# A change to a kernel

A Trainium2 kernel in raw Bass. Each change is traced through the code before it is run; then its result is given, and at the end why.

## The inputs

From the reference program:

~~~python
kernel_name = 'mk_early_fusion_d1_tok_img1024_r4_230333'
~~~

The reference program's inputs, by name, type and shape:

~~~text
x: float32 [64, 3, 96, 96]
txt: float32 [64, 32, 256]
L0_tok_W_lin: float32 [256, 768]
L0_tok_b_lin: float32 [256]
L0_tok_class_token: float32 [1, 1, 256]
L0_tok_position_embeddings: float32 [1, 37, 256]
L0_attn_W_dq: float32 [256, 64]
L0_attn_W_uq: float32 [64, 256]
L0_attn_q_ln_g: float32 [64]
L0_attn_q_ln_b: float32 [64]
L0_attn_W_dkv: float32 [256, 64]
L0_attn_W_ukv: float32 [64, 512]
L0_attn_kv_ln_g: float32 [64]
L0_attn_kv_ln_b: float32 [64]
L0_attn_W_o: float32 [256, 256]
L0_ffn_w12: float32 [8, 1024, 256]
L0_ffn_w3: float32 [8, 256, 512]
L0_ffn_gate_w: float32 [8, 256]
~~~

## The kernel

This version passes the check below. Parts that the changes do not touch are left out, as marked.

~~~python
import concourse.bass as bass
from concourse import mybir
from contextlib import ExitStack
P = 128
BATCH, IMG, TXT = 64, 36, 32
S = 1 + IMG + TXT
TOKENS = BATCH * S
TOKEN_TILES = -(-TOKENS // P)
PADDED = TOKEN_TILES * P
D = 256
F = 768
FK = F // P
DK = D // P
IMG_TOKENS = BATCH * IMG
PER_TILE = P // IMG
EMB = PER_TILE * IMG
IMG_TILES = -(-BATCH // PER_TILE)
HEADS, DH = 16, 16
GROUPS = 4
UNITS = HEADS // GROUPS
PAIR = 2 * S
PROJ = D // 4
E = 8
TOP = 2
HID = 512
HK = HID // P
TILES = (TOKENS * TOP - E) // P + E
SLOTS = TILES * P
REC = D + 4
REC_ID, REC_SLOT, REC_P1, REC_P2 = D, D + 1, D + 2, D + 3
OUT_ROWS = TOKENS + P
EPS = 1e-5
MASKED = -1e30
def build(nc, patches, txt, w_lin, b_lin, cls, pos, w_down, gamma, beta, w_uq, w_ukv, w_o, w12, w3, gate, out):
    fp32 = mybir.dt.float32
    i32 = mybir.dt.int32
    ALU = mybir.AluOpType
    ACT = mybir.ActivationFunctionType
    AX = mybir.AxisListType
    h_rows = nc.dram_tensor("h_rows", [PADDED, D], fp32, kind="Internal").ap()
    slot_rows = nc.dram_tensor("slot_rows", [SLOTS, REC], fp32, kind="Internal").ap()
    ctx = ExitStack()
    with ctx:
        sems = {}
        def sem(name):
            sems[name] = ctx.enter_context(nc.semaphore(name))
            return sems[name]
        def sb(stack, name, shape, dt=fp32):
            return stack.enter_context(nc.sbuf_tensor(name, shape, dt))
        def ps(stack, name, shape, dt=fp32):
            return stack.enter_context(nc.psum_tensor(name, shape, dt))
        rows = sb(ctx, "rows", [P, TOKEN_TILES, REC])
        scores_all = sb(ctx, "scores_all", [P, TOKEN_TILES, E])
        ident = sb(ctx, "ident", [P, P])
        consts_ready = sem("consts_ready")
        pads_cleared = sem("pads_cleared")
        until_gate(nc, sb, ps, sem, locals())
        route_and_experts(nc, ctx, sb, ps, sem, locals())
def until_gate(nc, sb, ps, sem, env):
    with ExitStack() as ctx:
        w_down_sb = sb(ctx, "w_down_sb", [P, DK, P])
        gamma_sb = sb(ctx, "gamma_sb", [P, 1])
        beta_sb = sb(ctx, "beta_sb", [P, 1])
        w_qk = sb(ctx, "w_qk", [P, UNITS, P])
        w_v = sb(ctx, "w_v", [P, D])
        w_o_sb = sb(ctx, "w_o_sb", [P, DK, D])
        gate_sb = sb(ctx, "gate_sb", [P, DK, E])
        minus_half = sb(ctx, "minus_half", [P, 2])
        c_t = sb(ctx, "c_t", [P, PADDED])
        o_t = sb(ctx, "o_t", [P, DK, PADDED])
        k_diag = sb(ctx, "k_diag", [P, UNITS, GROUPS, PAIR])
        v_sb = [sb(ctx, f"v_sb{n}", [S, HEADS, DH + 1]) for n in range(2)]
        env = {**env, **locals()}
        embed(nc, sb, ps, sem, env)
        compress(nc, sb, ps, sem, env)
        attention(nc, sb, ps, sem, env)
        output(nc, sb, ps, sem, env)
def after(eng, semaphore, value):
    if not (isinstance(value, int) and value <= 0):
        eng.wait_ge(semaphore, value)
def run_steps(eng, body, head, end, total):
    def peeled(n, count):
        body(n, n % 2, lambda k: 0 <= n - k < count)
    for n in range(head):
        peeled(n, total)
    with eng.Fori(0, (end - head) // 2) as i:
        for j in range(2):
            body(i * 2 + (head + j), (head + j) % 2, lambda k: True)
    return peeled
def parity_count(unit, s, par):
    return 16 * unit * (s // 2 + 1) if isinstance(s, int) else (s - par + 2) * (8 * unit)
def row_of(rows, t):
    if isinstance(t, int):
        return rows[:, t, 0:D]
    return rows[:, bass.ds(t, 1), 0:D].rearrange("p a d -> p (a d)")
def embed(nc, sb, ps, sem, env):
    ALU = env["ALU"]
    patches, txt, h_rows, slot_rows, ident = (env[n] for n in ("patches", "txt", "h_rows", "slot_rows", "ident"))
    w_down_sb, gamma_sb, beta_sb, w_qk, w_v, w_o_sb, gate_sb, minus_half, o_t, k_diag, v_sb = (
        env[n] for n in ("w_down_sb", "gamma_sb", "beta_sb", "w_qk", "w_v", "w_o_sb", "gate_sb", "minus_half",
                         "o_t", "k_diag", "v_sb"))
    out, consts_ready, pads_cleared = env["out"], env["consts_ready"], env["pads_cleared"]
    by_batch = h_rows[0:TOKENS, :].rearrange("(b s) d -> b s d", s=S)
    with ExitStack() as ctx:
        w_lin_sb = sb(ctx, "w_lin_sb", [P, FK, D])
        patch_sb = [sb(ctx, f"patch_sb{n}", [P, FK, EMB]) for n in range(2)]
        emb_sb = [sb(ctx, f"emb_sb{n}", [EMB, D]) for n in range(2)]
        base_sb = sb(ctx, "base_sb", [EMB, D])
        img_pos_sb = sb(ctx, "img_pos_sb", [EMB, D])
        cls_sb = sb(ctx, "cls_sb", [BATCH, D])
        cls_pos_sb = sb(ctx, "cls_pos_sb", [BATCH, D])
        zero_rows = sb(ctx, "zero_rows", [P, REC])
        ps_emb = [ps(ctx, f"ps_emb{n}", [P, 512])[0:EMB, 0:D] for n in range(2)]
        patch_in = [sem(f"patch_in{n}") for n in range(2)]
        w_lin_in, small_in, base_in = sem("w_lin_in"), sem("small_in"), sem("base_in")
        emb_mm, emb_added = sem("emb_mm"), sem("emb_added")
        emb_stored = [sem(f"emb_stored{n}") for n in range(2)]
        base_ready, rows_laid, zeros_made = sem("base_ready"), sem("rows_laid"), sem("zeros_made")
        SMALL = 8
        block = ctx.enter_context(nc.Block())
        def batches(t):
            return min(PER_TILE, BATCH - t * PER_TILE)
        @block.sync
        def _(sp):
            sp.dma_start(w_lin_sb[:, :, :], env["w_lin"].rearrange("(k p) d -> p k d", p=P)).then_inc(w_lin_in, 16)
            for t in range(IMG_TILES):
                n = batches(t) * IMG
                if t >= 2:
                    sp.wait_ge(emb_mm, t - 1)
                sp.dma_start(patch_sb[t % 2][:, :, 0:n],
                             patches[:, t * EMB:t * EMB + n].rearrange("(k p) n -> p k n", p=P)
                             ).then_inc(patch_in[t % 2], 16)
                if t == 1:
                    sp.dma_start(w_down_sb[:, :, :],
                                 env["w_down"].rearrange("(k p) d -> p k d", p=P)).then_inc(small_in, 16)
                    sp.dma_start(gamma_sb[:, :], env["gamma"]).then_inc(small_in, 16)
                    sp.dma_start(beta_sb[:, :], env["beta"]).then_inc(small_in, 16)
                    sp.wait_ge(zeros_made, 1)
                    spread = w_qk[:, :, :].rearrange("p u (g d) -> p (u g) d", g=GROUPS)
                    sp.dma_start(spread[0:PROJ, :, 0:DH],
                                 env["w_uq"].rearrange("p (h d) -> p h d", d=DH)).then_inc(small_in, 16)
                    sp.dma_start(spread[PROJ:P, :, 0:DH],
                                 env["w_ukv"][:, 0:D].rearrange("p (h d) -> p h d", d=DH)).then_inc(small_in, 16)
                    sp.dma_start(w_v[PROJ:P, :], env["w_ukv"][:, D:2 * D]).then_inc(small_in, 16)
                    sp.dma_start(w_o_sb[:, :, :],
                                 env["w_o"].rearrange("(k p) d -> p k d", p=P)).then_inc(small_in, 16)
                    sp.dma_start(gate_sb[:, :, :],
                                 env["gate"].rearrange("(k p) e -> p k e", p=P)).then_inc(small_in, 16)
            sp.wait_ge(small_in, 16 * SMALL)
        @block.gpsimd
        def _(pool):
            pool.memset(w_qk[:, :, :], 0.0).then_inc(zeros_made, 1)
            pool.memset(zero_rows[:, :], 0.0).then_inc(zeros_made, 1)
            pool.memset(minus_half[:, :], -0.5).then_inc(consts_ready, 1)
            for n in range(2):
                pool.memset(v_sb[n][:, :, :], 1.0).then_inc(consts_ready, 1)
            pool.memset(k_diag[:, :, :, :], 0.0).then_inc(consts_ready, 1)
            pool.memset(o_t[:, :, TOKENS:PADDED], 0.0).then_inc(consts_ready, 1)
            pool.memset(ident[:, :], 0.0).then_inc(consts_ready, 1)
            pool.wait_ge(consts_ready, 6)
            pool.affine_select(out=ident[:, :], in_=ident[:, :], compare_op=ALU.not_equal, fill=1.0, base=0,
                               pattern=[[-1, P]], channel_multiplier=1).then_inc(consts_ready, 1)
            pool.wait_ge(zeros_made, 2)
            for t in range(0, TILES, 4):
                pool.dma_start(slot_rows[t * P:(t + 4) * P, :].rearrange("(n p) c -> p n c", p=P),
                               zero_rows[:, :].unsqueeze(1).to_broadcast([P, 4, REC])).then_inc(pads_cleared, 16)
            pool.dma_start(out[PADDED:OUT_ROWS, :], zero_rows[0:OUT_ROWS - PADDED, 0:D]).then_inc(pads_cleared, 16)
            pool.dma_start(h_rows[TOKENS:PADDED, :], zero_rows[0:PADDED - TOKENS, 0:D]).then_inc(pads_cleared, 16)
            pool.wait_ge(pads_cleared, 16 * (TILES // 4 + 2))
        @block.scalar
        def _(act):
            act.dma_start(base_sb[:, :], env["b_lin"].to_broadcast([EMB, D])).then_inc(base_in, 16)
            for n in range(PER_TILE):
                act.dma_start(img_pos_sb[n * IMG:(n + 1) * IMG, :], env["pos"][1:1 + IMG, :]).then_inc(base_in, 16)
            act.dma_start(cls_sb[:, :], env["cls"].to_broadcast([BATCH, D])).then_inc(base_in, 16)
            act.dma_start(cls_pos_sb[:, :], env["pos"][0:1, :].to_broadcast([BATCH, D])).then_inc(base_in, 16)
            act.dma_start(by_batch[:, 1 + IMG:S, :], txt.rearrange("(b t) d -> b t d", t=TXT)).then_inc(rows_laid, 16)
            act.wait_ge(base_ready, 2)
            act.dma_start(by_batch[:, 0, :], cls_sb[:, :]).then_inc(rows_laid, 16)
            for t in range(IMG_TILES):
                act.wait_ge(emb_added, t + 1)
                for n in range(batches(t)):
                    act.dma_start(by_batch[t * PER_TILE + n, 1:1 + IMG, :],
                                  emb_sb[t % 2][n * IMG:(n + 1) * IMG, :]).then_inc(emb_stored[t % 2], 16)
            act.wait_ge(rows_laid, 32)
            for n in range(2):
                act.wait_ge(emb_stored[n], 16 * sum(batches(t) for t in range(n, IMG_TILES, 2)))
        @block.vector
        def _(dve):
            dve.wait_ge(base_in, 16 * (PER_TILE + 3))
            dve.tensor_tensor(base_sb[:, :], base_sb[:, :], img_pos_sb[:, :], ALU.add).then_inc(base_ready, 1)
            dve.tensor_tensor(cls_sb[:, :], cls_sb[:, :], cls_pos_sb[:, :], ALU.add).then_inc(base_ready, 1)
            dve.wait_ge(base_ready, 2)
            for t in range(IMG_TILES):
                n = batches(t) * IMG
                dve.wait_ge(emb_mm, t + 1)
                if t >= 2:
                    dve.wait_ge(emb_stored[t % 2], 16 * PER_TILE * (t // 2))
                dve.tensor_tensor(emb_sb[t % 2][0:n, :], ps_emb[t % 2][0:n, :], base_sb[0:n, :],
                                  ALU.add).then_inc(emb_added, 1)
        @block.tensor
        def _(pe):
            pe.wait_ge(w_lin_in, 16)
            for t in range(IMG_TILES):
                n = batches(t) * IMG
                pe.wait_ge(patch_in[t % 2], 16 * (t // 2 + 1))
                if t >= 2:
                    pe.wait_ge(emb_added, t - 1)
                for k in range(FK):
                    mm = pe.matmul(ps_emb[t % 2][0:n, :], patch_sb[t % 2][:, k, 0:n], w_lin_sb[:, k, :],
                                   start=(k == 0), stop=(k == FK - 1))
                mm.then_inc(emb_mm, 1)
def compress(nc, sb, ps, sem, env):
    ALU, ACT = env["ALU"], env["ACT"]
    h_rows, rows, ident, minus_half, w_down_sb, gamma_sb, beta_sb, c_t = (
        env[n] for n in ("h_rows", "rows", "ident", "minus_half", "w_down_sb", "gamma_sb", "beta_sb", "c_t"))
    with ExitStack() as ctx:
        stats1 = sb(ctx, "stats1", [P, 6])
        mv1 = sb(ctx, "mv1", [P, 2])
        rstd1 = sb(ctx, "rstd1", [P, 1])
        h_in = [sb(ctx, f"h_in{n}", [P, D]) for n in range(2)]
        xn = [sb(ctx, f"xn{n}", [P, D]) for n in range(2)]
        xn_t = [sb(ctx, f"xn_t{n}", [P, DK, P]) for n in range(2)]
        stats_c = sb(ctx, "stats_c", [P, 2, 6])
        mv_c = sb(ctx, "mv_c", [P, 2, 2])
        rstd_c = sb(ctx, "rstd_c", [P, 2])
        cn = [sb(ctx, f"cn{n}", [P, P]) for n in range(2)]
        ps_xt = [ps(ctx, f"ps_xt{n}", [P, 512])[:, 0:D].rearrange("p (k s) -> p k s", k=DK) for n in range(2)]
        ps_down = [ps(ctx, f"ps_down{n}", [P, 512])[:, 0:P] for n in range(2)]
        ps_ct = [ps(ctx, f"ps_ct{n}", [P, 512])[:, 0:P] for n in range(2)]
# ... lines 231 to 238 left out
        N = TOKEN_TILES
        HEAD, ALL = 5, N + 3
        END = HEAD + (N - HEAD) // 2 * 2
        block = ctx.enter_context(nc.Block())
        def run(eng, body):
            peeled = run_steps(eng, body, HEAD, END, N)
            for s in range(END, ALL):
                peeled(s, N)
        @block.sync
        def _(sp):
            def body(s, par, active):
                if active(0):
                    after(sp, xn_ready, s - 1)
                    after(sp, h_kept, s - 1)
                    src = h_rows[s * P:(s + 1) * P, :] if isinstance(s, int) else h_rows[bass.ds(s * P, P), :]
                    sp.dma_start(h_in[par][:, :], src).then_inc(loaded[par], 16)
            run(sp, body)
        @block.gpsimd
        def _(pool):
            def body(s, par, active):
                if active(0):
                    pool.wait_ge(mv1_done, s + 1)
                    after(pool, xn_ready, s)
                    pool.tensor_tensor(rstd1[:, :], mv1[:, 1:2], minus_half[:, 0:1], ALU.pow).then_inc(rstd1_done, 1)
                if active(2):
                    pool.wait_ge(mv_c_done, s - 1)
                    after(pool, cn_ready, s - 2)
                    pool.tensor_tensor(rstd_c[:, :], mv_c[:, :, 1], minus_half[:, :], ALU.pow).then_inc(rstd_c_done, 1)
                if active(0):
                    pool.wait_ge(rstd1_done, s + 1)
                    pool.tensor_copy(row_of(rows, s), h_in[par][:, :]).then_inc(h_kept, 1)
            run(pool, body)
        @block.scalar
        def _(act):
            def body(s, par, active):
                if active(3):
                    act.wait_ge(ct_done, s - 2)
                    b = s - 3
                    dst = c_t[:, b * P:(b + 1) * P] if isinstance(b, int) else c_t[:, bass.ds(b * P, P)]
                    act.activation(dst, ps_ct[1 - par], ACT.Identity, bias=beta_sb[:, 0:1],
                                   scale=gamma_sb[:, 0:1]).then_inc(ct_copied, 1)
                if active(1):
                    act.wait_ge(xt_done, s)
                    after(act, down_done, s - 2)
                    act.activation(xn_t[1 - par][:, :, :], ps_xt[1 - par], ACT.Copy).then_inc(xt_copied, 1)
            run(act, body)
        @block.tensor
        def _(pe):
            def body(s, par, active):
                if active(2):
                    pe.wait_ge(xt_copied, s - 1)
                    after(pe, cn_ready, s - 3)
                    for k in range(DK):
                        mm = pe.matmul(ps_down[par], xn_t[par][:, k, :], w_down_sb[:, k, :], start=(k == 0),
                                       stop=(k == DK - 1))
                    mm.then_inc(down_done, 1)
                if active(3):
                    pe.wait_ge(cn_ready, s - 2)
                    after(pe, ct_copied, s - 4)
                    pe.transpose(ps_ct[1 - par], cn[1 - par][:, :], ident[:, :]).then_inc(ct_done, 1)
                if active(1):
                    pe.wait_ge(xn_ready, s)
                    after(pe, xt_copied, s - 2)
                    for k in range(DK):
                        mm = pe.transpose(ps_xt[1 - par][:, k, :], xn[1 - par][:, k * P:(k + 1) * P], ident[:, :])
                    mm.then_inc(xt_done, 1)
            run(pe, body)
        @block.vector
        def _(dve):
            def body(s, par, active):
                if active(1):
                    dve.wait_ge(rstd1_done, s)
                    after(dve, xt_done, s - 2)
                    dve.tensor_scalar(xn[1 - par][:, :], h_in[1 - par][:, :], mv1[:, 0:1], rstd1[:, 0:1], ALU.subtract,
                                      ALU.mult).then_inc(xn_ready, 1)
                if active(3):
                    dve.wait_ge(rstd_c_done, s - 2)
                    after(dve, ct_done, s - 4)
                    for n in range(2):
                        last = dve.tensor_scalar(cn[1 - par][:, n * PROJ:(n + 1) * PROJ],
                                                 ps_down[1 - par][:, n * PROJ:(n + 1) * PROJ], mv_c[:, n, 0:1],
                                                 rstd_c[:, n:n + 1], ALU.subtract, ALU.mult)
                    last.then_inc(cn_ready, 1)
                if active(0):
                    dve.wait_ge(loaded[par], parity_count(1, s, par))
                    dve.bn_stats(stats1[:, :], h_in[par][:, :]).then_inc(stats1_done, 1)
                if active(2):
                    dve.wait_ge(down_done, s - 1)
                    dve.bn_stats(stats_c[:, 0, :], ps_down[par][:, 0:PROJ])
                if active(0):
                    dve.wait_ge(stats1_done, s + 1)
                if active(2):
                    dve.bn_stats(stats_c[:, 1, :], ps_down[par][:, PROJ:P]).then_inc(stats_c_done, 1)
                if active(0):
                    dve.bn_aggr(mv1[:, :], stats1[:, :]).then_inc(aggr1, 1)
                    dve.wait_ge(aggr1, s + 1)
                if active(2):
                    dve.wait_ge(stats_c_done, s - 1)
                if active(0):
                    dve.tensor_scalar(mv1[:, 1:2], mv1[:, 1:2], EPS, None, ALU.add).then_inc(mv1_done, 1)
                if active(2):
                    for n in range(2):
                        stat = dve.bn_aggr(mv_c[:, n, :], stats_c[:, n, :])
                    stat.then_inc(aggr_c, 1)
                    dve.wait_ge(aggr_c, s - 1)
                    dve.tensor_scalar(mv_c[:, :, 1], mv_c[:, :, 1], EPS, None, ALU.add).then_inc(mv_c_done, 1)
            run(dve, body)
def attention(nc, sb, ps, sem, env):
    ALU, ACT, AX = env["ALU"], env["ACT"], env["AX"]
    w_qk, w_v, c_t, o_t, k_diag, v_sb, ident = (
        env[n] for n in ("w_qk", "w_v", "c_t", "o_t", "k_diag", "v_sb", "ident"))
    with ExitStack() as ctx:
        c_pair = sb(ctx, "c_pair", [P, PAIR])
        q_t = sb(ctx, "q_t", [P, UNITS, PAIR])
        scores = [sb(ctx, f"scores{n}", [S, HEADS, S]) for n in range(2)]
        probs = [sb(ctx, f"probs{n}", [S, HEADS, S]) for n in range(2)]
        zeros_out = sb(ctx, "zeros_out", [S, HEADS, S])
        row_max = sb(ctx, "row_max", [S, HEADS])
        p_t = [sb(ctx, f"p_t{n}", [S, GROUPS * S]) for n in range(2)]
        inv_sum = sb(ctx, "inv_sum", [S, HEADS])
        o_norm = sb(ctx, "o_norm", [S, HEADS, DH])
        ps_scores = ps(ctx, "ps_scores", [P, UNITS, 512])
        ps_pt = [ps(ctx, f"ps_pt{n}", [P, 512]) for n in range(2)]
        ps_out = ps(ctx, "ps_out", [P, 512])
        ps_mixed = ps(ctx, "ps_mixed", [P, 512])
        ps_o = ps_out[0:S, 0:HEADS * (DH + 1)].rearrange("p (h d) -> p h d", h=HEADS)
        ps_v = ps_mixed[0:S, 0:D]
        ps_ot = ps_mixed[:, D:D + DK * S].rearrange("p (k s) -> p k s", k=DK)
        pair_ready = sem("pair_ready")
        qk_done, qk_copied = sem("qk_done"), sem("qk_copied")
        v_done, v_copied = sem("v_done"), sem("v_copied")
        scores_done, scores_copied, causal_done = sem("scores_done"), sem("scores_copied"), sem("causal_done")
        zero_marked, zero_masked, max_done, shifted, exp_done = (
            sem("zero_marked"), sem("zero_masked"), sem("max_done"), sem("shifted"), sem("exp_done"))
        pt_done, pt_copied, pv_unit = sem("pt_done"), sem("pt_copied"), sem("pv_unit")
        inv_done, o_ready, ot_done, ot_copied = sem("inv_done"), sem("o_ready"), sem("ot_done"), sem("ot_copied")
        HEAD, END, ALL = 6, BATCH, BATCH + 4
        block = ctx.enter_context(nc.Block())
        def run(eng, body):
            peeled = run_steps(eng, body, HEAD, END, BATCH)
            for s in range(END, ALL):
                peeled(s, BATCH)
        @block.gpsimd
        def _(pool):
            masked = pool.to_reg(MASKED)
            def body(s, par, active):
                if active(0) and par == 0:
                    after(pool, v_done, s)
                    src = c_t[:, s * S:s * S + PAIR] if isinstance(s, int) else c_t[:, bass.ds(s * S, PAIR)]
                    pool.tensor_copy(c_pair[:, :], src).then_inc(pair_ready, 2)
                if active(1):
                    copied = s if isinstance(s, int) else pool.to_reg(s)
                    pool.wait_ge(env["consts_ready"], 7)
                    pool.wait_ge(scores_copied, copied)
                    sc = scores[1 - par]
                    pool.affine_select(out=sc[:, :, :], in_=sc[:, :, :], compare_op=ALU.is_ge, fill=masked, base=0,
                                       pattern=[[0, HEADS], [-1, S]], channel_multiplier=1).then_inc(causal_done, 1)
            run(pool, body)
        @block.scalar
        def _(act):
            def body(s, par, active):
                if active(1):
                    act.wait_ge(scores_done, s)
                    after(act, shifted, s - 2)
                    act.activation(scores[1 - par][:, :, :].rearrange("p (u g) s -> p u (g s)", u=UNITS),
                                   ps_scores[0:S, :, 0:GROUPS * S], ACT.Copy).then_inc(scores_copied, 1)
                if active(4):
                    b = s - 4
                    act.wait_ge(ot_done, s - 3)
                    dst = o_t[:, :, b * S:(b + 1) * S] if isinstance(b, int) else o_t[:, :, bass.ds(b * S, S)]
                    act.activation(dst, ps_ot, ACT.Copy).then_inc(ot_copied, 1)
                def copy_turned(u):
                    n = (s - 3) * UNITS + u
                    act.wait_ge(pt_done, n + 1)
                    after(act, pv_unit, n - 1)
                    act.activation(p_t[u % 2][:, :], ps_pt[u % 2][0:S, 0:GROUPS * S], ACT.Copy).then_inc(pt_copied, 1)
                if active(3):
                    for u in range(UNITS):
                        copy_turned(u)
                if active(0) and par == 0:
                    act.wait_ge(qk_done, s + 2)
                    act.activation(q_t[:, :, :].rearrange("p (a u) s -> p a (u s)", a=2), ps_scores[:, 0:2, 0:2 * PAIR],
                                   ACT.Copy)
                    for g in range(GROUPS):
                        part = slice(32 * g, 32 * g + 32)
                        copy = act.activation(k_diag[part, :, g, :].rearrange("p (a u) s -> p a u s", a=2),
                                              ps_scores[part, 2:4, 0:2 * PAIR].rearrange("p a (u s) -> p a u s", u=2),
                                              ACT.Copy)
                    copy.then_inc(qk_copied, 2)
                if active(1):
                    act.wait_ge(v_done, s)
                    after(act, pv_unit, (s - 2) * UNITS)
                    act.activation(v_sb[1 - par][:, :, 0:DH], ps_v.rearrange("p (h d) -> p h d", h=HEADS),
                                   ACT.Copy).then_inc(v_copied, 1)
                if active(2):
                    act.wait_ge(shifted, s - 1)
                    act.activation(probs[par][:, :, :], probs[par][:, :, :], ACT.Exp,
                                   scale=float(DH) ** -0.5).then_inc(exp_done, 1)
            run(act, body)
        @block.tensor
        def _(pe):
            def body(s, par, active):
                if active(1):
                    pe.wait_ge(qk_copied, s + par)
                    after(pe, scores_copied, s - 1)
                    at = (1 - par) * S
                    for u in range(UNITS):
                        mm = pe.matmul(ps_scores[0:S, u, 0:GROUPS * S], q_t[:, u, at:at + S],
                                       k_diag[:, u, :, at:at + S], start=True, stop=True)
                    mm.then_inc(scores_done, 1)
                if active(4):
                    pe.wait_ge(o_ready, s - 3)
                    after(pe, v_copied, min(s - 1, BATCH) if isinstance(s, int) else s - 1)
                    for k in range(DK):
                        mm = pe.transpose(ps_ot[:, k, :],
                                          o_norm[:, k * (P // DH):(k + 1) * (P // DH), :].rearrange("p h d -> p (h d)"),
                                          ident[0:S, 0:S])
                    mm.then_inc(ot_done, 1)
                def turn(u):
                    n = (s - 3) * UNITS + u
                    if u == 0:
                        pe.wait_ge(exp_done, s - 2)
                    after(pe, pt_copied, n - 1)
                    for g in range(GROUPS):
                        mm = pe.transpose(ps_pt[u % 2][0:S, g * S:(g + 1) * S], probs[1 - par][:, u * GROUPS + g, :],
                                          ident[0:S, 0:S])
                    mm.then_inc(pt_done, 1)
                def times_v(u):
                    n = (s - 3) * UNITS + u
                    if u == 0:
                        pe.wait_ge(v_copied, s - 2)
                        after(pe, o_ready, s - 3)
                    pe.wait_ge(pt_copied, n + 1)
                    for g in range(GROUPS):
                        mm = pe.matmul(ps_o[:, u * GROUPS + g, :], p_t[u % 2][:, g * S:(g + 1) * S],
                                       v_sb[1 - par][:, u * GROUPS + g, :], start=True, stop=True)
                    mm.then_inc(pv_unit, 1)
                if active(3):
                    turn(0)
                    turn(1)
                if active(1):
                    after(pe, v_copied, s - 1)
                    after(pe, ot_copied, s - 3)
                    at = (1 - par) * S
                    pe.matmul(ps_v, c_pair[PROJ:P, at:at + S], w_v[PROJ:P, :], start=True, stop=True).then_inc(v_done, 1)
                if active(3):
                    times_v(0)
                    turn(2)
                    times_v(1)
                    turn(3)
                if active(0) and par == 0:
                    pe.wait_ge(pair_ready, s + 2)
                    after(pe, scores_copied, s)
                    for n, part in ((0, slice(0, PROJ)), (1, slice(PROJ, P))):
                        for u in range(UNITS):
                            mm = pe.matmul(ps_scores[:, 2 * n + u // 2, (u % 2) * PAIR:(u % 2 + 1) * PAIR],
                                           w_qk[part, u, :], c_pair[part, :], start=True, stop=True)
                    mm.then_inc(qk_done, 2)
                if active(3):
                    times_v(2)
                    times_v(3)
            run(pe, body)
        @block.vector
        def _(dve):
            def body(s, par, active):
                if active(4):
                    dve.wait_ge(pv_unit, (s - 3) * UNITS)
                    dve.reciprocal(inv_sum[:, :], ps_o[:, :, DH]).then_inc(inv_done, 1)
                if active(2):
                    dve.wait_ge(causal_done, s - 1)
                    dve.tensor_scalar(zeros_out[:, :, :], scores[par][:, :, :], 0.0, MASKED, ALU.is_equal,
                                      ALU.mult).then_inc(zero_marked, 1)
                if active(4):
                    dve.wait_ge(inv_done, s - 3)
                    after(dve, ot_done, s - 4)
                    dve.tensor_tensor(o_norm[:, :, :], ps_o[:, :, 0:DH],
                                      inv_sum[:, :].unsqueeze(2).to_broadcast([S, HEADS, DH]),
                                      ALU.mult).then_inc(o_ready, 1)
                if active(2):
                    dve.wait_ge(zero_marked, s - 1)
                    dve.tensor_tensor(scores[par][:, :, :], scores[par][:, :, :], zeros_out[:, :, :],
                                      ALU.add).then_inc(zero_masked, 1)
                    dve.wait_ge(zero_masked, s - 1)
                    dve.tensor_reduce(row_max[:, :], scores[par][:, :, :], AX.X, ALU.max).then_inc(max_done, 1)
                    dve.wait_ge(max_done, s - 1)
                    after(dve, pt_done, (s - 3) * UNITS)
                    dve.tensor_tensor(probs[par][:, :, :], scores[par][:, :, :],
                                      row_max[:, :].unsqueeze(2).to_broadcast([S, HEADS, S]),
                                      ALU.subtract).then_inc(shifted, 1)
            run(dve, body)
def output(nc, sb, ps, sem, env):
    ALU, ACT = env["ALU"], env["ACT"]
    out, rows, scores_all, ident, minus_half, w_o_sb, gate_sb, o_t = (
        env[n] for n in ("out", "rows", "scores_all", "ident", "minus_half", "w_o_sb", "gate_sb", "o_t"))
    with ExitStack() as ctx:
        o_tile = [sb(ctx, f"o_tile{n}", [P, DK, P]) for n in range(2)]
        h_out = [sb(ctx, f"h_out{n}", [P, D]) for n in range(2)]
        stats2 = sb(ctx, "stats2", [P, 6])
        mv2 = sb(ctx, "mv2", [P, 2])
        rstd2 = sb(ctx, "rstd2", [P, 1])
        xn2 = [sb(ctx, f"xn2{n}", [P, D]) for n in range(2)]
        xn2_t = [sb(ctx, f"xn2_t{n}", [P, DK, P]) for n in range(2)]
        ps_wo = [ps(ctx, f"ps_wo{n}", [P, 512])[:, 0:D] for n in range(2)]
        ps_x2t = [ps(ctx, f"ps_x2t{n}", [P, 512])[:, 0:D].rearrange("p (k s) -> p k s", k=DK) for n in range(2)]
        ps_gate = [ps(ctx, f"ps_gate{n}", [P, 512])[:, 0:E] for n in range(2)]
        o_ready, wo_done, h_out_ready = sem("o_tile_ready"), sem("wo_done"), sem("h_out_ready")
        h_stored = [sem(f"h_stored{n}") for n in range(2)]
        stats2_done, aggr2, mv2_done, rstd2_done = (
            sem("stats2_done"), sem("aggr2"), sem("mv2_done"), sem("rstd2_done"))
        xn2_ready, row_kept = sem("xn2_ready"), sem("row_kept")
        x2t_done, x2t_copied, gate_done, gate_copied = (
            sem("x2t_done"), sem("x2t_copied"), sem("gate_done"), sem("gate_copied"))
        N = TOKEN_TILES
        HEAD, ALL = 5, N + 3
        END = HEAD + (N - HEAD) // 2 * 2
        block = ctx.enter_context(nc.Block())
        def run(eng, body):
            peeled = run_steps(eng, body, HEAD, END, N)
            for s in range(END, ALL):
                peeled(s, N)
        @block.sync
        def _(sp):
            def body(s, par, active):
                if active(1):
                    sp.wait_ge(h_out_ready, s)
                    b = s - 1
                    dst = out[b * P:(b + 1) * P, :] if isinstance(b, int) else out[bass.ds(b * P, P), :]
                    sp.dma_start(dst, h_out[1 - par][:, :]).then_inc(h_stored[1 - par], 16)
            run(sp, body)
            for n in range(2):
                sp.wait_ge(h_stored[n], 16 * len(range(n, N, 2)))
        @block.gpsimd
        def _(pool):
            def body(s, par, active):
                if active(1):
                    pool.wait_ge(mv2_done, s)
                    after(pool, xn2_ready, s - 1)
                    pool.tensor_tensor(rstd2[:, :], mv2[:, 1:2], minus_half[:, 0:1], ALU.pow).then_inc(rstd2_done, 1)
                if active(2):
                    pool.wait_ge(xn2_ready, s - 1)
                    pool.tensor_copy(row_of(rows, s - 2), xn2[par][:, :]).then_inc(row_kept, 1)
            run(pool, body)
        @block.scalar
        def _(act):
            def body(s, par, active):
                if active(0):
                    after(act, wo_done, s - 1)
                    src = o_t[:, :, s * P:(s + 1) * P] if isinstance(s, int) else o_t[:, :, bass.ds(s * P, P)]
                    act.activation(o_tile[par][:, :, :], src, ACT.Copy).then_inc(o_ready, 1)
                if active(3):
                    act.wait_ge(x2t_done, s - 2)
                    after(act, gate_done, s - 4)
                    act.activation(xn2_t[1 - par][:, :, :], ps_x2t[1 - par], ACT.Copy).then_inc(x2t_copied, 1)
            run(act, body)
        @block.tensor
        def _(pe):
            def body(s, par, active):
                if active(0):
                    pe.wait_ge(o_ready, s + 1)
                    after(pe, h_out_ready, s - 1)
                    for k in range(DK):
                        mm = pe.matmul(ps_wo[par], o_tile[par][:, k, :], w_o_sb[:, k, :], start=(k == 0),
                                       stop=(k == DK - 1))
                    mm.then_inc(wo_done, 1)
                if active(2):
                    pe.wait_ge(xn2_ready, s - 1)
                    after(pe, x2t_copied, s - 3)
                    for k in range(DK):
                        mm = pe.transpose(ps_x2t[par][:, k, :], xn2[par][:, k * P:(k + 1) * P], ident[:, :])
                    mm.then_inc(x2t_done, 1)
                if active(3):
                    pe.wait_ge(x2t_copied, s - 2)
                    after(pe, gate_copied, s - 4)
                    for k in range(DK):
                        mm = pe.matmul(ps_gate[1 - par], xn2_t[1 - par][:, k, :], gate_sb[:, k, :], start=(k == 0),
                                       stop=(k == DK - 1))
                    mm.then_inc(gate_done, 1)
            run(pe, body)
        @block.vector
        def _(dve):
            def body(s, par, active):
                if active(1):
                    b = s - 1
                    dve.wait_ge(wo_done, s)
                    after(dve, h_stored[1 - par], 16 * (b // 2) if isinstance(b, int) else (b - (1 - par)) * 8)
                    dve.tensor_tensor(h_out[1 - par][:, :], ps_wo[1 - par], row_of(rows, b),
                                      ALU.add).then_inc(h_out_ready, 1)
                if active(2):
                    dve.wait_ge(rstd2_done, s - 1)
                    after(dve, x2t_done, s - 3)
                    after(dve, row_kept, s - 3)
                    dve.tensor_scalar(xn2[par][:, :], h_out[par][:, :], mv2[:, 0:1], rstd2[:, 0:1], ALU.subtract,
                                      ALU.mult).then_inc(xn2_ready, 1)
                if active(1):
                    dve.wait_ge(h_out_ready, s)
                    dve.bn_stats(stats2[:, :], h_out[1 - par][:, :]).then_inc(stats2_done, 1)
                    dve.wait_ge(stats2_done, s)
                if active(3):
                    b = s - 3
                    dve.wait_ge(gate_done, b + 1)
                    dst = (scores_all[:, b, :] if isinstance(b, int)
                           else scores_all[:, bass.ds(b, 1), :].rearrange("p a e -> p (a e)"))
                    dve.tensor_copy(dst, ps_gate[1 - par]).then_inc(gate_copied, 1)
                if active(1):
                    dve.bn_aggr(mv2[:, :], stats2[:, :]).then_inc(aggr2, 1)
                    dve.wait_ge(aggr2, s)
                    dve.tensor_scalar(mv2[:, 1:2], mv2[:, 1:2], EPS, None, ALU.add).then_inc(mv2_done, 1)
            run(dve, body)
def route_and_experts(nc, outer, sb, ps, sem, env):
# ... lines 648 to 650 left out
    NT = TOKEN_TILES
    ctx = ExitStack()
    with ctx:
# ... lines 654 to 656 left out
        before = sb(ctx, "before", [P, P])
# ... lines 658 to 712 left out
        HEAD, END, ALL = 4, TILES, TILES + 2
        block = ctx.enter_context(nc.Block())
        @block.gpsimd
        def _(pool):
            pool.iota(token_i[:, :], pattern=[[P, NT]], base=1, channel_multiplier=1).then_inc(made, 1)
            pool.iota(iota_i[:, 0:E], pattern=[[-1, E]], base=E, channel_multiplier=0).then_inc(made, 1)
            pool.iota(iota_i[:, E:E + TILES], pattern=[[1, TILES]], base=0, channel_multiplier=0).then_inc(made, 1)
            pool.iota(iota_i[:, P - 1:P], pattern=[[0, 1]], base=0, channel_multiplier=1).then_inc(made, 1)
            pool.memset(ones[:, :], 1.0).then_inc(made, 1)
            pool.wait_ge(made, 5)
            pool.affine_select(out=before[:, :], in_=ones[:, :], compare_op=ALU.is_gt, fill=0.0, base=0,
                               pattern=[[1, P]], channel_multiplier=-1).then_inc(made, 1)
            pool.wait_ge(slots_ready, 1)
            for b in range(NT):
                real = min(P, TOKENS - b * P)
                for n in range(TOP):
                    pool.indirect_dma_start(
                        out=slot_rows[:, :],
                        out_offset=bass.IndirectOffsetOnAxis(ap=slot_i[0:real, n, b:b + 1], axis=0),
                        in_=rows[0:real, b, :], in_offset=None, bounds_check=SLOTS - 1).then_inc(scattered, 16)
            last_row = pool.to_reg(OUT_ROWS - 1)
            def body(s, par, active):
                if active(2):
                    t = s - 2
                    added = 16 * t if isinstance(t, int) else pool.to_reg(t * 16)
                    done = t + 1 if isinstance(t, int) else pool.to_reg(t + 1)
                    pool.wait_ge(slots_ready, 1)
                    after(pool, y_added, added)
                    pool.wait_ge(y_ready, done)
                    pool.wait_ge(dest_known, done)
                    pool.indirect_dma_start(
                        out=out[:, :], out_offset=bass.IndirectOffsetOnAxis(ap=dest[par][:, 0:1], axis=0),
                        in_=y_sb[par][:, :], in_offset=None, bounds_check=last_row,
                        compute_op=ALU.add).then_inc(y_added, 16)
            peeled = run_steps(pool, body, HEAD, END, TILES)
            for s in range(END, ALL):
                peeled(s, TILES)
            pool.wait_ge(y_added, 16 * TILES)
        @block.sync
        def _(sp):
            sp.wait_ge(scattered, 16 * NT * TOP)
            def body(s, par, active):
                if active(0):
                    after(sp, xt_done, s - 1)
                    after(sp, dest_known, s - 1)
                    after(sp, weight_known, s - 1)
                    src = slot_rows[s * P:(s + 1) * P, :] if isinstance(s, int) else slot_rows[bass.ds(s * P, P), :]
                    sp.dma_start(x_in[par][:, :], src).then_inc(x_loaded[par], 16)
            peeled = run_steps(sp, body, HEAD, END, TILES)
# ... lines 762 to 764 left out
            def link(ins):
                links[0] += 1
                ins.then_inc(chain, 1)
                dve.wait_ge(chain, links[0])
            def per_expert(ap):
                return ap.unsqueeze(2).to_broadcast([P, NT, E])
# ... lines 771 to 862 left out
        def _(act):
            for e in range(E):
                act.dma_start(W12[:, e * DK * 2 * HID:(e + 1) * DK * 2 * HID].rearrange("p (k h) -> p k h", k=DK),
                              env["w12"][e].rearrange("(k p) h -> p k h", p=P)).then_inc(weights_in, 16)
                act.dma_start(W3[:, e * HK * D:(e + 1) * HK * D].rearrange("p (c d) -> p c d", c=HK),
                              env["w3"][e].rearrange("(c p) d -> p c d", p=P)).then_inc(weights_in, 16)
            act.wait_ge(gap_ready, 1)
            act.activation(small[:, :], small[:, :], ACT.Exp).then_inc(gap_exp, 1)
            def body(s, par, active):
                if active(0):
                    act.wait_ge(xt_done, s + 1)
                    after(act, h_done, s - 1)
                    act.activation(x_t[par][:, :, :], ps_xt[:, :, :], ACT.Copy).then_inc(xt_copied, 1)
                if active(2):
                    act.wait_ge(ht_done, s - 1)
                    act.activation(hidden_t[0][:, :, :], ps_ht[:, :, :], ACT.Copy).then_inc(ht_copied, 1)
                if active(1):
                    act.wait_ge(h_done, s)
                    after(act, hidden_ready, s - 1)
                    act.activation(gated[:, :], ps_h[1 - par][:, 0, :], ACT.Silu).then_inc(silu_done, 1)
            peeled = run_steps(act, body, HEAD, END, TILES)
            for s in range(END, ALL):
                peeled(s, TILES)
        @block.tensor
        def _(pe):
            pe.wait_ge(both_ready, 1)
            pe.wait_ge(made, 6)
            choice = both[:, :, :].rearrange("p b e -> p (b e)")
            pe.matmul(ps_prefix, before[:, :], choice, start=True, stop=True)
            pe.matmul(ps_total, ones[:, :], choice, start=True, stop=True).then_inc(prefix_done, 1)
            pe.wait_ge(slots_ready, 1)
            pe.wait_ge(tile_expert_ready, 1)
            pe.wait_ge(weights_in, 16 * 2 * E)
            def body(s, par, active):
                if active(0):
                    pe.wait_ge(x_loaded[par], 16 * (s // 2 + 1) if isinstance(s, int) else (s - par + 2) * 8)
                    after(pe, xt_copied, s)
                    for k in range(DK):
                        mm = pe.transpose(ps_xt[:, k, :], x_in[par][:, k * P:(k + 1) * P], ident[:, :])
                    mm.then_inc(xt_done, 1)
                if active(2):
                    pe.wait_ge(hidden_ready, s - 1)
                    for c in range(HK):
                        mm = pe.transpose(ps_ht[:, c, :], hidden[par][:, c * P:(c + 1) * P], ident[:, :])
                    mm.then_inc(ht_done, 1)
                if active(1):
                    t = s - 1
                    e = expert_of(t)
                    pe.wait_ge(xt_copied, t + 1)
                    after(pe, hidden_ready, t - 1)
                    for half in range(2):
                        for k in range(DK):
                            mm = pe.matmul(ps_h[1 - par][:, half, :], x_t[1 - par][:, k, :],
                                           W12[:, bass.ds(e * (DK * 2 * HID) + (k * 2 + half) * HID, HID)],
                                           start=(k == 0), stop=(k == DK - 1))
                    mm.then_inc(h_done, 1)
                if active(2):
                    t = s - 2
                    e = expert_of(t)
                    pe.wait_ge(ht_copied, t + 1)
                    after(pe, y_ready, t)
                    for c in range(HK):
                        mm = pe.matmul(ps_y[:, 0:D], hidden_t[0][:, c, :],
                                       W3[:, bass.ds(e * (HK * D) + c * D, D)],
                                       start=(c == 0), stop=(c == HK - 1))
                    mm.then_inc(y_done, 1)
            def expert_of(t):
                at = tile_expert_i[0:1, t:t + 1] if isinstance(t, int) else tile_expert_i[0:1, bass.ds(t, 1)]
                return pe.value_load(at, min_val=0, max_val=E - 1)
            peeled = run_steps(pe, body, HEAD, END, TILES)
            for s in range(END, ALL):
                peeled(s, TILES)
def kernel(**inputs):
# ... lines 936 to 962 left out
    args = {k: nc.dram_tensor(k, v.shape, mb.dt.from_np(v.dtype), kind="ExternalInput").ap() for k, v in arrays.items()}
    out = nc.dram_tensor("out", [OUT_ROWS, D], mb.dt.float32, kind="ExternalOutput").ap()
# ... lines 965 to 968 left out
~~~

## The check

Each version is built for the chip and then run in the instruction-level simulator with its race detector on. The run must end, and the outputs must be finite and agree with the reference within bounds. A version can fail by a data race, a semaphore race, a deadlock, NaN or inf, wrong values, a read of memory that it has not written, or a refusal by the build. The simulator fills memory that was never written with NaN and refuses most reads of bytes that still belong to an earlier tile. The race detector takes semaphore waits and drains, with what follows from them, as order. Queue order serves between TensorE's matmuls and transposes, except in the row-tile case below; on another engine it does not order a compute instruction's write after an earlier compute instruction's read, whatever the distance. It also counts as data races, when nothing orders them, two engines on one PSUM bank and 32-partition quadrant, reads included; two matmuls from different row tiles of one tiling mode into one bank and quadrant; and two Pool instructions in which different Q7 cores both read or both write the same 16 partitions, the cores being counted from each operand's start partition. A wait on an engine's compute instruction covers its earlier compute instructions. Most reads of SBUF or PSUM bytes last written under another tensor's name are refused, padding included.

## Change 1, to the kernel above

~~~diff
--- before.py
+++ after.py
@@ -61,7 +61,7 @@
         w_down_sb = sb(ctx, "w_down_sb", [P, DK, P])
         gamma_sb = sb(ctx, "gamma_sb", [P, 1])
         beta_sb = sb(ctx, "beta_sb", [P, 1])
-        w_qk = sb(ctx, "w_qk", [P, UNITS, P])
+        w_qk = [sb(ctx, f"w_qk{n}", [P, UNITS, P]) for n in range(2)]
         w_v = sb(ctx, "w_v", [P, D])
         w_o_sb = sb(ctx, "w_o_sb", [P, DK, D])
         gate_sb = sb(ctx, "gate_sb", [P, DK, E])
@@ -135,11 +135,11 @@
                                  env["w_down"].rearrange("(k p) d -> p k d", p=P)).then_inc(small_in, 16)
                     sp.dma_start(gamma_sb[:, :], env["gamma"]).then_inc(small_in, 16)
                     sp.dma_start(beta_sb[:, :], env["beta"]).then_inc(small_in, 16)
-                    sp.wait_ge(zeros_made, 1)
-                    spread = w_qk[:, :, :].rearrange("p u (g d) -> p (u g) d", g=GROUPS)
-                    sp.dma_start(spread[0:PROJ, :, 0:DH],
+                    sp.wait_ge(zeros_made, 3)
+                    spread = [w[:, :, :].rearrange("p u (g d) -> p (u g) d", g=GROUPS) for w in w_qk]
+                    sp.dma_start(spread[0][0:PROJ, :, 0:DH],
                                  env["w_uq"].rearrange("p (h d) -> p h d", d=DH)).then_inc(small_in, 16)
-                    sp.dma_start(spread[PROJ:P, :, 0:DH],
+                    sp.dma_start(spread[1][PROJ:P, :, 0:DH],
                                  env["w_ukv"][:, 0:D].rearrange("p (h d) -> p h d", d=DH)).then_inc(small_in, 16)
                     sp.dma_start(w_v[PROJ:P, :], env["w_ukv"][:, D:2 * D]).then_inc(small_in, 16)
                     sp.dma_start(w_o_sb[:, :, :],
@@ -149,7 +149,9 @@
             sp.wait_ge(small_in, 16 * SMALL)
         @block.gpsimd
         def _(pool):
-            pool.memset(w_qk[:, :, :], 0.0).then_inc(zeros_made, 1)
+            for w in w_qk:
+                pool.memset(w[:, :, :], 0.0).then_inc(zeros_made, 1)
+            pool.memset(w_v[0:PROJ, :], 0.0).then_inc(zeros_made, 1)
             pool.memset(zero_rows[:, :], 0.0).then_inc(zeros_made, 1)
             pool.memset(minus_half[:, :], -0.5).then_inc(consts_ready, 1)
             for n in range(2):
@@ -160,7 +162,7 @@
             pool.wait_ge(consts_ready, 6)
             pool.affine_select(out=ident[:, :], in_=ident[:, :], compare_op=ALU.not_equal, fill=1.0, base=0,
                                pattern=[[-1, P]], channel_multiplier=1).then_inc(consts_ready, 1)
-            pool.wait_ge(zeros_made, 2)
+            pool.wait_ge(zeros_made, 4)
             for t in range(0, TILES, 4):
                 pool.dma_start(slot_rows[t * P:(t + 4) * P, :].rearrange("(n p) c -> p n c", p=P),
                                zero_rows[:, :].unsqueeze(1).to_broadcast([P, 4, REC])).then_inc(pads_cleared, 16)
@@ -397,8 +399,16 @@
         @block.scalar
         def _(act):
             def body(s, par, active):
-                if active(1):
-                    act.wait_ge(scores_done, s)
+                def copy_turned(u):
+                    n = (s - 3) * UNITS + u
+                    act.wait_ge(pt_done, n + 1)
+                    after(act, pv_unit, n - 1)
+                    act.activation(p_t[u % 2][:, :], ps_pt[u % 2][0:S, 0:GROUPS * S], ACT.Copy).then_inc(pt_copied, 1)
+                if active(3):
+                    copy_turned(0)
+                    copy_turned(1)
+                if active(1):
+                    act.wait_ge(scores_done, s * UNITS)
                     after(act, shifted, s - 2)
                     act.activation(scores[1 - par][:, :, :].rearrange("p (u g) s -> p u (g s)", u=UNITS),
                                    ps_scores[0:S, :, 0:GROUPS * S], ACT.Copy).then_inc(scores_copied, 1)
@@ -407,14 +417,9 @@
                     act.wait_ge(ot_done, s - 3)
                     dst = o_t[:, :, b * S:(b + 1) * S] if isinstance(b, int) else o_t[:, :, bass.ds(b * S, S)]
                     act.activation(dst, ps_ot, ACT.Copy).then_inc(ot_copied, 1)
-                def copy_turned(u):
-                    n = (s - 3) * UNITS + u
-                    act.wait_ge(pt_done, n + 1)
-                    after(act, pv_unit, n - 1)
-                    act.activation(p_t[u % 2][:, :], ps_pt[u % 2][0:S, 0:GROUPS * S], ACT.Copy).then_inc(pt_copied, 1)
-                if active(3):
-                    for u in range(UNITS):
-                        copy_turned(u)
+                if active(3):
+                    copy_turned(2)
+                    copy_turned(3)
                 if active(0) and par == 0:
                     act.wait_ge(qk_done, s + 2)
                     act.activation(q_t[:, :, :].rearrange("p (a u) s -> p a (u s)", a=2), ps_scores[:, 0:2, 0:2 * PAIR],
@@ -438,14 +443,23 @@
         @block.tensor
         def _(pe):
             def body(s, par, active):
-                if active(1):
-                    pe.wait_ge(qk_copied, s + par)
-                    after(pe, scores_copied, s - 1)
+                def score(u):
                     at = (1 - par) * S
+                    if u == 0:
+                        pe.wait_ge(qk_copied, s + par)
+                        after(pe, scores_copied, s - 1)
+                    pe.matmul(ps_scores[0:S, u, 0:GROUPS * S], q_t[:, u, at:at + S], k_diag[:, u, :, at:at + S],
+                              start=True, stop=True).then_inc(scores_done, 1)
+                def project(n):
+                    if n == 0:
+                        pe.wait_ge(pair_ready, s + 2)
+                        after(pe, scores_copied, s)
                     for u in range(UNITS):
-                        mm = pe.matmul(ps_scores[0:S, u, 0:GROUPS * S], q_t[:, u, at:at + S],
-                                       k_diag[:, u, :, at:at + S], start=True, stop=True)
-                    mm.then_inc(scores_done, 1)
+                        mm = pe.matmul(ps_scores[:, 2 * n + u // 2, (u % 2) * PAIR:(u % 2 + 1) * PAIR],
+                                       w_qk[n][:, u, :], c_pair[:, :], start=True, stop=True)
+                    mm.then_inc(qk_done, 1)
+                if active(1):
+                    score(0)
                 if active(4):
                     pe.wait_ge(o_ready, s - 3)
                     after(pe, v_copied, min(s - 1, BATCH) if isinstance(s, int) else s - 1)
@@ -475,28 +489,32 @@
                     mm.then_inc(pv_unit, 1)
                 if active(3):
                     turn(0)
+                if active(1):
+                    score(1)
+                if active(3):
                     turn(1)
+                if active(1):
+                    score(2)
+                if active(3):
+                    times_v(0)
+                    turn(2)
+                if active(1):
+                    score(3)
                 if active(1):
                     after(pe, v_copied, s - 1)
                     after(pe, ot_copied, s - 3)
                     at = (1 - par) * S
-                    pe.matmul(ps_v, c_pair[PROJ:P, at:at + S], w_v[PROJ:P, :], start=True, stop=True).then_inc(v_done, 1)
-                if active(3):
-                    times_v(0)
-                    turn(2)
+                    pe.matmul(ps_v, c_pair[:, at:at + S], w_v[:, :], start=True, stop=True).then_inc(v_done, 1)
+                if active(3):
                     times_v(1)
                     turn(3)
+                    times_v(2)
                 if active(0) and par == 0:
-                    pe.wait_ge(pair_ready, s + 2)
-                    after(pe, scores_copied, s)
-                    for n, part in ((0, slice(0, PROJ)), (1, slice(PROJ, P))):
-                        for u in range(UNITS):
-                            mm = pe.matmul(ps_scores[:, 2 * n + u // 2, (u % 2) * PAIR:(u % 2 + 1) * PAIR],
-                                           w_qk[part, u, :], c_pair[part, :], start=True, stop=True)
-                    mm.then_inc(qk_done, 2)
-                if active(3):
-                    times_v(2)
+                    project(0)
+                if active(3):
                     times_v(3)
+                if active(0) and par == 0:
+                    project(1)
             run(pe, body)
         @block.vector
         def _(dve):
~~~

### Trace

1. The diff, hunk by hunk.
   - `w_qk` becomes two tensors `w_qk0` and `w_qk1`, each [128, 4, 128].
   - The SP wait on `zeros_made` goes from 1 to 3. `w_uq` is loaded into `spread[0]`, partitions 0:64, and the key part of `w_ukv` into `spread[1]`, partitions 64:128.
   - Pool adds memsets of the second `w_qk` and of `w_v[0:PROJ]`. Its later wait goes from 2 to 4.
   - ACT in attention: `copy_turned(0)` and `(1)` move ahead of the scores copy, while `(2)` and `(3)` stay after the ot copy. The scores wait becomes `s * UNITS`.
   - PE: `score(u)` and `project(n)` are split out. `scores_done` gets one increment per unit and `qk_done` one per half. Matmuls on `c_pair` now span 128 rows, and the issue order changes.

2. Space. The growth is 2048 bytes per partition. The persistent tensors are rows 36400, scores_all 1120, ident 512, small weights and constants 8272 (with both `w_qk`), c_t 17920, o_t 35840, k_diag 8832 and v_sb 2176, which makes 111072. Attention adds about 28200, so roughly 139 KB against about 208 KiB usable. PSUM is unchanged at 4+2+1+1 = 8 banks.

3. `zeros_made`. Pool increments in the order w_qk0 (1), w_qk1 (2), w_v[0:64] (3), zero_rows (4). Could an SP DMA land before a memset? SP waits for 3, which covers both `w_qk` tensors, and the `w_v` DMA writes partitions 64:128, disjoint from the memset. Pool's `wait_ge(zeros_made, 4)` covers `zero_rows` before the DMAs that read it. All these memsets start at partition 0, so each core keeps its own partitions. `SMALL` is still 8, with eight DMAs: w_down, gamma, beta, two spreads, w_v, w_o, gate.

4. Values. Is any newly read row unwritten or nonzero? `w_qk[0][64:128]`, `w_qk[1][0:64]` and `w_v[0:64]` are zero from the memsets, and `c_pair` is copied over all 128 partitions from `c_t`. Each 128-row product therefore equals the old 64-row one plus finite values times zero. The last pair, s=62, reads columns 4278 to 4416, inside TOKENS = 4416. The 16 pad columns per head stay zero, so the `k_diag` copies still put zeros there.

5. Counts. At s=1 four `score` calls bring `scores_done` to 4, and ACT waits 4. At s=30 the count is 120 against 120; at s=64 it is 256 against 256. No other line waits on it. `qk_done`: s=0 gives 1 then 2, and ACT waits 2; at s=30 it reaches 32 after `project(1)`, and ACT waits 32. The first half alone leaves 31, so the read of banks 0 and 1 cannot start early. Both semaphores have PE as their only incrementer.

6. Deadlock, middle trip s=10. The units are n=28..31.
   - PE order: score0; ot; turn0; score1; turn1; score2; times_v0; turn2; score3; v; times_v1; turn3; times_v2; project0; times_v3; project1.
   - ACT order: turned0, turned1, scores, ot, turned2, turned3, qk, v, exp.
   - score0 waits `qk_copied` 10 and `scores_copied` 9, both from earlier bodies. ot waits `o_ready` 7, which needs `pv_unit` 28 from body 9, and `v_copied` 9. turn0 waits `exp_done` 8, from ACT's body 9.
   - turned0 needs `pt_done` 29 and turned1 needs 30 with `pv_unit` 28: met by turn0, turn1 and body 9.
   - Does the scores copy, needing 40, wait on something behind it? score3 is behind times_v0 and turn2, which both need `pt_copied` 29, given by turned0. That copy was moved ahead of the scores copy, so the possible cycle is open.
   - v on PE needs `ot_copied` 7: the ot copy follows the scores copy and needs only `ot_done` 7. turned2 needs `pt_done` 31 and `pv_unit` 29; times_v1 and turn3 need `pt_copied` 30; turned3 needs `pt_done` 32 and `pv_unit` 30; times_v2 needs 31.
   - project0 needs `pair_ready` 12, whose Pool copy needs `v_done` 10, and `scores_copied` 10. Both precede. times_v3 needs 32, supplied before ACT waits for `qk_done` 12. ACT's v copy needs `pv_unit` 32, all issued. The chain completes.

7. Prologue. s=0 runs only the two projections. s=1 runs four scores and v. s=3 has turn0 waiting `exp_done` 1, from ACT's body 2, and `pt_copied` at −1, which is skipped. Each wait points backward.

8. PSUM banks. score(u) writes bank u after `scores_copied` s−1 and `qk_copied`; both ACT reads are then finished, and scores 1..3 inherit that on the PE queue. `project(0)` waits `scores_copied` s before banks 0 and 1, and `project(1)` follows it. `ps_pt` reuse keeps n−1, and `ps_out` is guarded by `o_ready`. Row tiles: projections and v now use all 128 rows, and the 69-row operands start at partition 0, so no different row tiles of one mode meet.

9. `ps_mixed` at the tail deserves its own look, since v no longer runs from s=65. Can the transposes of s=66 meet ACT's ot copy of s=65? In body 65 the ot copy sits before turned2, and PE's `times_v(2)` waits for that copy's `pt_copied`, which covers the earlier ACT copy. Body 66 still has active(3) (batch 63), so the same wait orders body 67's transposes. The moved turned0 and turned1 would not give this order, but turned2 does.

10. SBUF reuse. ACT overwrites `q_t` and `k_diag` after `qk_done`, later than every score of that body on PE. Pool's next `c_pair` write waits `v_done` of body s+2, after `project(1)` of body s. `p_t` keeps its `pv_unit` n−1 guard; `v_sb` waits `(s-2)*UNITS`. `scores` and `probs` keep their `shifted` and `pt_done` waits, whose counts are unaffected by the reorder.

11. Legality. Matmul outputs stay in one bank: 276 fp32 for scores and for two packed projections, 256 for v. `w_qk[n][:, u, :]` is a plain [128, 128] stationary operand, and the lists reach both stages through `env`. The `s * UNITS` form matches the arithmetic of `(s - 3) * UNITS`.

12. Weighing. No fault follows from the printed lines. The riskiest new access is the scores read gated through `score(3)` behind `times_v(0)`; it is closed by `copy_turned(0)` standing ahead of `act.wait_ge(scores_done, s * UNITS)`. The tail of `ps_mixed` comes next, closed by `pe.wait_ge(pt_copied, n + 1)` in `times_v(2)`. The forecast is a pass.

Verdict before the run: it passes the check (chance of passing: 93 in 100).

### Result

The version passed the check.

## Why change 1 passed

A near version deadlocked:

~~~text
DeadlockException: Deadlock detected!
simulate(): machine quiescent with 46 timeline(s) still parked — deadlock:
  core 0 I-1007: parked on SemWait { wait: SyncWait { sync_type: semaphore, id: 138, ant_name: Some("scores_copied"), wait_mode: sem_ge_imm, wait_value: Some(3), wait_reg: None }, receive_overhead_ns: 35 }
  core 0 I-1071: parked on SemWait { wait: SyncWait { sync_type: semaphore, id: 137, ant_name: Some("scores_done"), wait_mode: sem_ge_imm, wait_value: Some(12), wait_reg: None }, receive_overhead_ns: 4 }
[cut]
~~~

From that version to this one:

~~~diff
--- before.py
+++ after.py
@@ -400,4 +400,12 @@
         def _(act):
             def body(s, par, active):
+                def copy_turned(u):
+                    n = (s - 3) * UNITS + u
+                    act.wait_ge(pt_done, n + 1)
+                    after(act, pv_unit, n - 1)
+                    act.activation(p_t[u % 2][:, :], ps_pt[u % 2][0:S, 0:GROUPS * S], ACT.Copy).then_inc(pt_copied, 1)
+                if active(3):
+                    copy_turned(0)
+                    copy_turned(1)
                 if active(1):
                     act.wait_ge(scores_done, s * UNITS)
@@ -410,12 +418,7 @@
                     dst = o_t[:, :, b * S:(b + 1) * S] if isinstance(b, int) else o_t[:, :, bass.ds(b * S, S)]
                     act.activation(dst, ps_ot, ACT.Copy).then_inc(ot_copied, 1)
-                def copy_turned(u):
-                    n = (s - 3) * UNITS + u
-                    act.wait_ge(pt_done, n + 1)
-                    after(act, pv_unit, n - 1)
-                    act.activation(p_t[u % 2][:, :], ps_pt[u % 2][0:S, 0:GROUPS * S], ACT.Copy).then_inc(pt_copied, 1)
-                if active(3):
-                    for u in range(UNITS):
-                        copy_turned(u)
+                if active(3):
+                    copy_turned(2)
+                    copy_turned(3)
                 if active(0) and par == 0:
                     act.wait_ge(qk_done, s + 2)
~~~

The change interleaves score matmuls with the turned batch's work on PE. In a body with both `active(1)` and `active(3)`, `score(3)` now follows `times_v(0)` and `turn(2)` on PE. `times_v(0)` waits `pe.wait_ge(pt_copied, n + 1)`, and ACT supplies that count in `copy_turned(0)`. ACT's scores copy waits `act.wait_ge(scores_done, s * UNITS)`, which needs `score(3)`. The cycle stays open because `copy_turned(0)` and `copy_turned(1)` now stand ahead of that wait.

The near version kept all four `copy_turned` calls behind the scores copy. Its first body with both stages is s=3: `scores_done` must reach 12, but PE has issued 4 + 4 + 3 = 11 scores and stops in `times_v(0)` for `pt_copied` 1. ACT is parked on 12, the value printed for I-1071. `scores_copied` then stays at 2, which fits I-1007 parked on 3, likely Pool's wait before its `affine_select`. The printed part of the message does not show PE's wait, so that leg comes from the code. The rule is in the code: each engine's stream is in order, so a wait must not stand ahead of the instruction that its own producer needs.

On a chip. No chip run of this version is shown, and a pass in the simulator leaves that open.

The trace in hindsight. The forecast was right. Step 6 decided it: it asked whether the scores copy waits on something behind it and closed this with `copy_turned(0)` ahead of the wait. The near version's deadlock at 12 confirms that line.

Step 2 holds. Its items sum to 36400 + 1120 + 512 + 8272 + 17920 + 35840 + 8832 + 2176 = 111072. The small weights and constants are w_down 1024, gamma and beta 8, both `w_qk` 4096, w_v 1024, w_o 2048, gate 64 and minus_half 8, which give 8272. The attention tensors total 28200 bytes, as the step says. The pass also settles the tail of `ps_mixed` in the checker.

To carry over. When matmuls that together feed one counted wait are spread among other work on PE, check at the first body where both stages are active that everything PE must receive before the last of them is issued by the other engine ahead of that wait.
